# A change to a kernel

A Trainium2 kernel in raw Bass. Each change is traced through the code before it is run; then its result is given, and at the end why.

## The inputs

From the reference program:

~~~python
kernel_name = 'mk_hybrid_d1_jaxref_r8_8c681b'
~~~

The reference program's inputs, by name, type and shape:

~~~text
L0_attn_a_x: float32 [16, 256, 128]
L0_attn_a_gamma: float32 [1, 1, 128]
L0_attn_a_beta: float32 [1, 1, 128]
L0_attn_a_w_qkv: float32 [128, 384]
L0_attn_a_w_out: float32 [128, 128]
L0_attn_a_b_out: float32 [128]
L0_attn_b_w_qkv: float32 [384, 128]
L0_attn_b_b_qkv: float32 [384]
L0_attn_b_w_o: float32 [128, 128]
L0_attn_b_b_o: float32 [128]
L0_attn_b_w_iq: float32 [256, 128]
L0_attn_b_b_iq: float32 [256]
L0_attn_b_w_ik: float32 [64, 128]
L0_attn_b_b_ik: float32 [64]
L0_attn_b_w_iw: float32 [4, 128]
L0_attn_b_b_iw: float32 [4]
L0_ffn_Wr: float32 [128, 8]
L0_ffn_br: float32 [8]
L0_ffn_W1: float32 [8, 128, 512]
L0_ffn_b1: float32 [8, 512]
L0_ffn_W2: float32 [8, 512, 128]
L0_ffn_b2: float32 [8, 128]
~~~

## The kernel

This version passes the check below. Parts that the changes do not touch are left out, as marked.

~~~python
from contextlib import ExitStack
import numpy as np
import concourse.bass as bass
from concourse import mybir
F32 = mybir.dt.float32
BF16 = mybir.dt.bfloat16
I32 = mybir.dt.int32
U32 = mybir.dt.uint32
ALU = mybir.AluOpType
ACT = mybir.ActivationFunctionType
AX = mybir.AxisListType
P = 128
B, S, D = 16, 256, 128
C = S // P
T = B * C
TOKENS = B * S
HEADS, DIM_HEAD = 4, 32
IDX_HEADS, IDX_DIM, TOP_K = 4, 64, 32
E, F = 8, 512
FC = F // P
NT = T + E - 1
RAISED = {0: (1,), 1: (2, 3), 2: (4,), 3: (5,), 4: (6,), 5: (7,)}
SHIFTED = {0: (0,), 1: (1,), 2: (2, 3), 3: (4,), 4: (5,), 5: (6,), 6: (7,)}
TURN, HEAD = 8, 8
LIST, EXPERTS = 32, 20
TE_LEN = 48
EARLY = 24
EPS = 1e-5
ROW = 2 * D + 1
NEG = -3.0e38
KEEP_SLOTS, KEEP_ROUTE, KEEP_RANK, KEEP_GATHER, KEEP_STATS, KEEP_START = 22, 28, 8, 44, 14, 12
AHEAD = (3, 8)
MAGIC = 1.5 * 2.0**30
W1_AT, B1_AT, B2_AT, W2_AT = 0, F, F + FC, F + FC + D
W1_LEN, W_LEN = W2_AT, W2_AT + F
CONSTS = [("ident", P), ("blocks", P), ("ones", P), ("below", P), ("cos", S), ("sin", S), ("jth", TE_LEN),
          ("down", E), ("keep", E * T), ("step", E), ("part", 1)]
FIRST = 3 * P
CONST_AT, CONST_LEN = {}, 0
for _name, _len in CONSTS:
    CONST_AT[_name] = (CONST_LEN, CONST_LEN + _len)
    CONST_LEN += _len
def constant_table():
    half = D // 2
    inv = (1.0 / 10000.0 ** (np.arange(half, dtype=np.float32) / np.float32(half))).astype(np.float32)
    ang = (np.arange(S, dtype=np.float32)[:, None] * inv[None, :]).astype(np.float32)
    cos, sin = np.cos(ang).T, np.sin(ang).T
    rows = np.arange(P)
    t = {
        "ident": np.eye(P),
        "blocks": rows[:, None] // DIM_HEAD == rows[None, :] // DIM_HEAD,
        "below": np.where(rows[:, None] < rows[None, :], 0.0, -1.0),
        "ones": np.ones((P, P)),
        "cos": np.concatenate([cos, cos]),
        "sin": np.concatenate([-sin, sin]),
        "jth": np.broadcast_to(np.arange(TE_LEN) * P, (P, TE_LEN)),
        "down": np.broadcast_to(E - np.arange(E), (P, E)),
        "keep": np.broadcast_to(np.arange(E * T) % T != 0, (P, E * T)),
        "step": np.broadcast_to(np.arange(E) * P, (P, E)),
        "part": rows[:, None],
    }
    return np.concatenate([np.asarray(t[n], np.float32).reshape(P, -1) for n, _ in CONSTS], axis=1)
class Step:
    def __init__(self, base, unroll=1, turn=0):
        self.base, self.unroll, self.turn = base, unroll, turn
    def item(self, lag):
        return self.base - lag + self.unroll * self.turn
    def slot(self, lag, ring):
        return (self.base - lag) % ring
    def lap(self, lag, ring):
        return (self.base - lag) // ring + self.unroll // ring * self.turn
    def on(self, lag, items):
        return not isinstance(self.turn, int) or 0 <= self.base - lag < items
def steps(eng, items, lag, head, unroll, ahead=0):
    turns = (items - ahead - head) // unroll
    for s in range(head):
        yield Step(s)
    with eng.Fori(0, turns) as turn:
        for k in range(unroll):
            yield Step(head + k, unroll, turn)
    for s in range(head + turns * unroll, items + lag):
        yield Step(s)
def after(eng, sem, count):
    if not isinstance(count, int) or count > 0:
        eng.wait_ge(sem, count)
def alone(eng, sem, count, passed):
    if isinstance(count, int):
        after(eng, sem, count)
    else:
        eng.wait_ge(sem, count)
        eng.sem_inc(passed, 1)
def build(nc, x, w_attn, w_idx, w_experts, b1_cols, b2, w_router, cols, b_out, b_o, b_iw, b_r, consts, out):
    with ExitStack() as ctx:
        def sb(name, shape, dt=F32):
            return ctx.enter_context(nc.sbuf_tensor(name, shape, dt))
        def sem(name):
            return ctx.enter_context(nc.semaphore(name))
        def sems(name, n):
            return [sem(f"{name}{i}") for i in range(n)]
        bank = [ctx.enter_context(nc.psum_tensor(f"bank{i}", [P, 512], F32)) for i in range(8)]
        rows_dram = [nc.dram_tensor(f"rows{i}", [TOKENS, ROW], F32, kind="Internal").ap() for i in range(2)]
        x2_dram = nc.dram_tensor("x2", [TOKENS, D], F32, kind="Internal").ap()
        X = sb("X", [P, T, D])
        cst = sb("cst", [P, CONST_LEN])
        WE = sb("WE", [P, E, W_LEN])
        WA = sb("WA", [P, 4 * D])
        WR = sb("WR", [P, E])
        COL = sb("COL", [P, 10])
        WB = sb("WB", [P, 10 * D])
        WVO = sb("WVO", [P, D])
        bout_bc = sb("bout_bc", [P, D])
        bo_bc = sb("bo_bc", [P, D])
        bv_bc = sb("bv_bc", [P, D])
        bv_rep = sb("bv_rep", [P, P])
        biw_bc = sb("biw_bc", [P, IDX_HEADS])
        br_bc = sb("br_bc", [P, E])
        zero = sb("zero", [P, 1])
        exp0 = sb("exp0", [P, 1])
        far = sb("far", [P, 1])
        mhalf = sb("mhalf", [P, 2, T // 4])
        eps = sb("eps", [P, 2 * C])
        xf = [sb(f"xf{i}", [P, C, D]) for i in range(2)]
        xfT = [sb(f"xfT{i}", [P, S]) for i in range(2)]
        stat3 = sb("stat3", [P, C, 6])
        mv3 = [sb(f"mv3_{i}", [P, C, 2]) for i in range(2)]
        vpe3 = sb("vpe3", [P, C])
        rs3 = [sb(f"rs3_{i}", [P, C]) for i in range(2)]
        logits = sb("logits", [P, T, E])
        def const(name):
            a, b = CONST_AT[name]
            return cst[:, a:b]
        ident, ones = const("ident"), const("ones")
        mv1 = sb("mv1", [P, T, 2])
        stat1 = sb("stat1", [P, T, 6])
        v1 = sb("v1", [P, 2, T])
        r1 = sb("r1", [P, 2, T])
        xs = sb("xs", [P, 2, T])
        xa = [sb(f"xa{i}", [P, C, D]) for i in range(2)]
        xaT = [sb(f"xaT{i}", [P, S]) for i in range(4)]
        kneg = [sb(f"kneg{i}", [P, 1]) for i in range(2)]
        ekT = [sb(f"ekT{i}", [P, S]) for i in range(2)]
# ... lines 142 to 158 left out
        pb = sb("pb", [P, E])
        slot_tab = sb("slot_tab", [P, P, T], BF16)
        tile_tab = sb("tile_tab", [P, T, T], BF16)
        col128 = sb("col128", [P, T], BF16)
        tile_of = sb("tile_of", [P, T], BF16)
        place = sb("place", [P, T], BF16)
        oneh_slot = sb("oneh_slot", [P, P, T], BF16)
        is_tile = sb("is_tile", [P, T, T], BF16)
        oneh_tile = sb("oneh_tile", [P, 2, T, T], BF16)
# ... lines 168 to 179 left out
        G_RING = 4
# ... lines 181 to 222 left out
        for n in "ab":
            tails.append({k: sem(f"{n}t_{k}") for k in
                          ("x", "st", "xf", "T", "xfT", "R", "lg") + (("mv", "ve", "rs") if n == "a" else ())} | {
                          "store": sems(f"{n}t_store", 2), "rest": sem(f"{n}t_rest")})
        rt = {k: sem(f"r_{k}") for k in ("v", "sub", "exp", "exp0", "gate", "rank", "tot", "tab", "tiles", "part", "col", "slots",
                                        "inv", "idx", "te", "mask")}
        ffns = [{k: sem(f"f{n}_{k}") for k in
# ... lines 230 to 235 left out
        def xrows(dram, b, lo, hi):
            return dram[bass.ds(b * S, S), lo:hi].rearrange("(c p) d -> p c d", p=P)
        def tiles(b):
            return bass.ds(b * C, C)
        def late(b):
            return bank[2] if isinstance(b, int) and b >= B - 3 and b % 2 else bank[6]
        def loaded(engine, table, at, count, top):
            _, values = nc.values_load_multi_w_load_instructions(
                table[0:1, bass.ds(at, count)], engines=(engine,), min_val=0, max_val=top,
                skip_runtime_bounds_check_because="they were clamped when they were written")
            return values
        def incidences(eng, lag):
            yield from (Step(s) for s in range(NT + lag))
        def opens(st, lag):
            return st.base <= T and ((st.base - HEAD) % TURN == 0 or st.base == lag or st.base == T)
        block = ctx.enter_context(nc.Block())
        @block.sync
        def _(sp):
# ... lines 254 to 272 left out
            def store_rows(n, st, lag, x_of):
                t, dram = tails[n], rows_dram[n]
                b, r = st.item(lag), st.slot(lag, 2)
                sp.wait_ge(t["xf"], b + 1)
                sp.dma_start(xrows(dram, b, 0, D), xf[r][:, :, :]).then_inc(t["store"][r], 16)
                sp.wait_ge(t["x"], b + 1)
                sp.dma_start(xrows(dram, b, D, 2 * D), x_of(b, r)).then_inc(t["store"][r], 16)
            def store_gates(n):
                for k, (lo, hi) in enumerate(((0, EARLY), (EARLY, T))):
                    sp.wait_ge(rt["gate"], 2 * n + k + 1)
                    sp.dma_start(rows_dram[n][lo * P:hi * P, 2 * D:ROW].rearrange("(c p) d -> p c d", p=P),
                                 gate[:, lo:hi].unsqueeze(2), allow_slow_non_contiguous=True).then_inc(tails[n]["rest"], 16)
            for st in steps(sp, B, 0, 4, 2):
                store_rows(0, st, 0, lambda b, r: X[:, tiles(b), :])
# ... lines 287 to 298 left out
        def _(pool):
# ... lines 300 to 302 left out
            pool.memset(mhalf[:, :, :], -0.5).then_inc(c_half, 1)
            pool.iota(slot_tab[:, :, :], [[-1, P], [0, T]], base=-1, channel_multiplier=0,
                      allow_small_or_imprecise_dtypes=True).then_inc(rt["tab"], 1)
            pool.iota(tile_tab[:, :, :], [[1, T], [0, T]], base=0, channel_multiplier=0,
# ... lines 307 to 311 left out
            def deviations(g, lo=0, hi=per):
                cs = slice(g * per + lo, g * per + hi)
                pool.wait_ge(a_var, g + 1)
                pool.tensor_tensor(r1[:, :, cs], v1[:, :, cs], mhalf[:, :, lo:hi], ALU.pow).then_inc(a_pow, 1)
            deviations(0, 0, C)
            deviations(0, C)
            def rstd(t, vpe, mv, rs, b, r):
                pool.wait_ge(t["mv"], b + 1)
                after(pool, t["rs"], b)
                pool.tensor_tensor(vpe[:, :], mv[r][:, :, 1], eps[:, 0:C], ALU.add).then_inc(t["ve"], 1)
                pool.wait_ge(t["ve"], b + 1)
                after(pool, t["xf"] if "xf" in t else t["xb"], b - 1)
                pool.tensor_tensor(rs[r][:, :], vpe[:, :], mhalf[:, 0, 0:C], ALU.pow).then_inc(t["rs"], 1)
            for st in steps(pool, B, 3, 7, 4, ahead=1):
                for g in RAISED.get(st.base, ()):
                    deviations(g)
                if st.on(1, B):
# ... lines 329 to 331 left out
                    pool.tensor_tensor(xres[r][:, :, :], xres[r][:, :, :],
                                       bout_bc[:, :].unsqueeze(1).to_broadcast([P, C, D]), ALU.add).then_inc(a_xres, 1)
                if st.on(3, B):
                    rstd(tails[0], vpe3, mv3, rs3, st.item(3), st.slot(3, 2))
# ... lines 336 to 357 left out
            def gather_x(b):
                r = b % 2
                after(pool, b_["x"][r], 16 * C * (b // 2))
                for c in range(C):
                    t = b * C + c
                    pool.indirect_dma_start(X[:, t, :], None, x2_dram,
                                            bass.IndirectOffsetOnAxis(ap=pidx[:, t:t + 1], axis=0)
                                            ).then_inc(b_["x"][r], 16)
            def inverse_std(u):
                r = u % 2
                lo, hi = (0 if u + 2 < B else C), (2 * C if u >= 2 else C)
                pool.wait_ge(b_["mv"], u + 3)
                after(pool, b_["xb"], min(u + 1, B))
                after(pool, tails[1]["xf"], u - 3)
                pool.tensor_tensor(vpe2[r][:, lo:hi], mv2[r][:, lo:hi, 1], eps[:, lo:hi], ALU.add).then_inc(b_["ve"], 1)
                pool.wait_ge(b_["ve"], u + 3)
                pool.tensor_tensor(rs2[r][:, lo:hi], vpe2[r][:, lo:hi], mhalf[:, 0, lo:hi], ALU.pow).then_inc(b_["rs"], 1)
            def add_heads(b, r, c):
                pool.wait_ge(b_["prt"], C * b + c + 1)
                after(pool, b_["s1"], C * (b - 1))
                pool.tensor_tensor(head_sum[r][:, c, :], part[r][:, c, 0, :], part[r][:, c, 1, :],
                                   ALU.add).then_inc(b_["hs"], 1)
# ... lines 380 to 387 left out
            for s in range(B + 2):
                b, r = s, s % 2
                if b < B:
                    after(pool, tails[1]["xf"], b - 2)
                    pool.wait_ge(b_["pje"], 8 * b + 7)
                    pool.tensor_tensor(qk[r][:, 0:2, :], qk[r][:, 0:2, :], const("cos").unsqueeze(1).to_broadcast([P, 2, S]),
                                       ALU.mult).then_inc(b_["rp"], 1)
                    pool.tensor_tensor(qk[r][:, 2:4, :], qk[r][:, 2:4, :], const("sin").unsqueeze(1).to_broadcast([P, 2, S]),
                                       ALU.mult).then_inc(b_["rp"], 1)
                    add_heads(b, r, 0)
                    pool.wait_ge(b_["rp"], 2 * (b + 1))
                    after(pool, b_["S"], C * (b - 1))
                    pool.tensor_tensor(qr[r][:, :, :], qk[r][:, 0:2, :], qk[r][:, 2:4, :], ALU.add).then_inc(b_["qr"], 1)
                    add_heads(b, r, 1)
                inverse_std(s)
                if b + 3 < B:
                    gather_x(b + 3)
                if b < B:
                    after(pool, tails[1]["xf"], b - 1)
                    pool.wait_ge(b_["xb"], b + 1)
                    pool.tensor_tensor(X[:, b * C:(b + 1) * C, :], X[:, b * C:(b + 1) * C, :],
                                       bo_bc[:, :].unsqueeze(1).to_broadcast([P, C, D]), ALU.add).then_inc(b_["xo"], 1)
            experts_pool(1)
        @block.tensor
        def _(pe):
            def router(n, b, r, where, spare=0):
                t = tails[n]
                pe.wait_ge(t["xfT"], b + 1)
                after(pe, t["lg"], b - spare)
                for c in range(C):
                    mm = pe.matmul(where[:, c * E:(c + 1) * E], xfT[r][:, c * P:(c + 1) * P], WR[:, :], start=True, stop=True)
                mm.then_inc(t["R"], 1)
            def keep_clock(count, where):
                for i in range(count):
                    pe.transpose(where, ident, ident)
            def turn_xf(n, b, r, where, spare=0):
                t = tails[n]
                pe.wait_ge(t["xf"], b + 1)
                after(pe, t["xfT"], b - spare)
                after(pe, t["lg"], b - spare)
                for c in range(C):
                    mm = pe.transpose(where[:, c * P:(c + 1) * P], xf[r][:, c, :], ident)
                mm.then_inc(t["T"], 1)
            pe.wait_ge(ld_c, 48)
            keep_clock(KEEP_START, bank[7][:, 0:P])
            for st in steps(pe, B, 6, 7, 4, ahead=1):
                b, r = st.item(0), st.slot(0, 2)
                if st.on(0, B):
                    pe.wait_ge(a_xa, b + 1)
                    after(pe, a_xaT, b)
                    for c in range(C):
                        mm = pe.transpose(bank[2][:, c * P:(c + 1) * P], xa[r][:, c, :], ident)
                    mm.then_inc(a_T, 1)
                if st.on(1, B):
                    p, q = st.item(1), st.slot(1, 2)
                    pe.wait_ge(a_exp, p + 1)
                    after(pe, a_ek, p)
                    for c in range(C):
                        mm = pe.transpose(bank[5][:, c * P:(c + 1) * P], ekT[q][:, c * P:(c + 1) * P], ident)
                    mm.then_inc(a_ekT, 1)
                if st.on(2, B):
                    p, q = st.item(2), st.slot(2, 2)
                    pe.wait_ge(a_cm, p + 1)
                    pe.matmul(bank[3][:, D:2 * D], cm[q][:, :], WA[:, 3 * D:4 * D], start=True, stop=True).then_inc(a_G, 1)
                if st.base == 6:
                    pe.wait_ge(ld_w, 64)
                if st.base >= B + 2:
                    if st.on(5, B):
                        keep_clock(3, bank[1][:, 0:P])
                        turn_xf(0, st.item(5), st.slot(5, 2), late(st.item(5)), 1)
                if st.on(6, B):
                    router(0, st.item(6), st.slot(6, 2), late(st.item(6))[:, S:S + C * E],
                           int(st.base >= B + 4))
                if st.on(0, B):
                    k = st.slot(0, 4)
                    pe.wait_ge(a_xaT, b + 1)
                    after(pe, a_exp, b)
                    pe.matmul(bank[0][:, 0:S], WA[:, D:2 * D], xaT[k][:, :], start=True, stop=True).then_inc(a_K, 1)
                    after(pe, a_va, b)
                    for c in range(C):
                        mm = pe.matmul(bank[1][:, c * D:(c + 1) * D], xaT[k][:, c * P:(c + 1) * P],
                                       WA[:, 2 * D:3 * D], start=True, stop=True)
                    mm.then_inc(a_V, 1)
                if st.on(2, B):
                    p, q = st.item(2), st.slot(2, 2)
                    pe.wait_ge(a_Gs, p + 1)
                    after(pe, a_Hs, p)
                    pe.matmul(bank[7][:, 0:D], WA[:, 0:D], Gs[q][:, :], start=True, stop=True).then_inc(a_H, 1)
                if st.on(5, B) and st.base < B + 2:
                    turn_xf(0, st.item(5), st.slot(5, 2), bank[6])
                if st.on(1, B):
                    p, q = st.item(1), st.slot(1, 2)
                    pe.wait_ge(a_ek, p + 1)
                    pe.wait_ge(a_va, p + 1)
                    after(pe, a_Gs, p)
                    for c in range(C):
                        mm = pe.matmul(bank[3][:, 0:D], va[q][:, c, :], ek[q][:, c, :], start=(c == 0), stop=(c == C - 1))
                    mm.then_inc(a_ctx, 1)
                if st.on(2, B):
                    p, q = st.item(2), st.slot(2, 2)
                    pe.wait_ge(a_Hs, p + 1)
                    after(pe, tails[0]["x"], p)
                    for c in range(C):
                        mm = pe.matmul(bank[4][:, c * D:(c + 1) * D], xaT[st.slot(2, 4)][:, c * P:(c + 1) * P], Hs[q][:, :],
                                       start=True, stop=True)
                    mm.then_inc(a_out, 1)
            def route_tensor(n):
                keep_clock(KEEP_RANK, bank[1][:, 0:P])
                pe.wait_ge(rt["rank"], n + 1)
                pe.matmul(bank[0][:, 0:E], const("below"), incl[:, :, T - 1], start=True, stop=True)
                pe.matmul(bank[0][:, E:2 * E], ones, incl[:, :, T - 1], start=True, stop=True).then_inc(rt["tot"], 1)
                if n == 0:
                    pe.wait_ge(ld_wb, 48)
                    pe.wait_ge(b_["row"], 1)
                    pe.matmul(bank[3][:, 0:D], bv_rep[:, :], WB[:, 7 * D:8 * D], start=True, stop=True)
                    pe.matmul(bank[4][:, 0:D], WB[:, 8 * D:9 * D], WB[:, 7 * D:8 * D], start=True, stop=True).then_inc(b_["wvo"], 1)
                keep_clock(KEEP_SLOTS, bank[2][:, 0:P])
                pe.wait_ge(rt["part"], n + 1)
                pe.wait_ge(rt["col"], n + 1)
                for c in range(T):
                    if c % (T // 2) == 0:
                        pe.wait_ge(rt["slots"], 2 * n + c // (T // 2) + 1)
                    mm = pe.matmul(bank[1][:, 0:2 * T].rearrange("p (a j) -> p a j", a=2), oneh_slot[:, :, c],
                                   oneh_tile[:, :, :, c], start=(c == 0), stop=(c == T - 1))
                mm.then_inc(rt["inv"], 1)
                keep_clock(KEEP_ROUTE, bank[2][:, 0:P])
            def experts_tensor(n):
                f = ffns[n]
                pe.wait_ge(rt["te"], n + 1)
                for s in range(NT + 2):
                    st = Step(s)
                    if s == 0:
                        tile = loaded(mybir.EngineType.PE, ti, 0, LIST, T - 1)
                        expert = loaded(mybir.EngineType.PE, te, 0, EXPERTS, E - 1)
                    if s - 1 == LIST:
                        tile = loaded(mybir.EngineType.PE, ti, LIST, NT - LIST, T - 1)
                    if s - 2 == EXPERTS:
                        expert = loaded(mybir.EngineType.PE, te, EXPERTS, NT - EXPERTS, E - 1)
                    if st.on(0, T):
                        j, r = st.item(0), st.slot(0, 2)
                        g = st.slot(0, G_RING)
                        pe.wait_ge(f["g"][g], 16 * (st.lap(0, G_RING) + 1))
                        after(pe, f["xgT"], j - 1)
                        pe.transpose(bank[6 + r][:, 0:P], xg[:, j, 0:D], ident).then_inc(f["T"], 1)
                    if st.on(1, NT):
                        j, r = st.item(1), st.slot(1, 2)
                        pe.wait_ge(f["xgT"], min(j + 1, T))
                        pe.wait_ge(f["w1"], j + 1)
                        after(pe, f["hA"], 2 * (j - 1))
                        after(pe, f["hV"], 2 * (j - 1))
                        moving = xgT[:, bass.ds(tile[(s - 1) % LIST], 1), :].rearrange("p a d -> p (a d)")
                        for k in range(FC):
                            mm = pe.matmul(bank[r + 2 * (k // 2)][:, k % 2 * P:(k % 2 + 1) * P],
                                           w1[st.slot(1, 4)][:, k * P:(k + 1) * P], moving, start=True, stop=True)
                            if k % 2:
                                mm.then_inc(f["H"], 1)
                    if st.on(2, NT):
                        j, r = st.item(2), st.slot(2, 2)
                        pe.wait_ge(f["hA"], 2 * (j + 1))
                        pe.wait_ge(f["hV"], 2 * (j + 1))
                        after(pe, f["yb"], j - 1)
                        for k in range(FC):
                            mm = pe.matmul(bank[4 + r][:, 0:D], hT[r][:, k, :],
                                           WE[:, bass.ds(expert[(s - 2) % EXPERTS], 1), W2_AT + k * D:W2_AT + (k + 1) * D
                                              ].rearrange("p a d -> p (a d)"), start=(k == 0), stop=(k == FC - 1))
                        mm.then_inc(f["Y"], 1)
            route_tensor(0)
            experts_tensor(0)
            pe.wait_ge(ffns[0]["y"], NT)
            pe.wait_ge(b_["vo"], 2)
            keep_clock(KEEP_GATHER, bank[4][:, 0:P])
            pe.wait_ge(b_["x"][0], 16 * C)
            keep_clock(KEEP_STATS, bank[4][:, 0:P])
            def turn_rows(b, r):
                pe.wait_ge(b_["xb"], b + 1)
                for c in range(C):
                    mm = pe.transpose(bank[4][:, c * P:(c + 1) * P], xb[r][:, c, :], ident)
                mm.then_inc(b_["T"], 1)
            turn_rows(0, 0)
            for st in (Step(s) for s in range(B + 4)):
                def project(pair):
                    b, r = st.item(0), st.slot(0, 2)
                    after(pe, b_["pje"], 8 * b + 2 * (pair - 1))
                    for i in (2 * pair, 2 * pair + 1):
                        to = bank[2 + pair % 2][:, i % 2 * S:(i % 2 + 1) * S]
                        if i < 7:
                            mm = pe.matmul(to, WB[:, i * D:(i + 1) * D], xbT[r][:, :], start=True, stop=True)
                        else:
                            for c in range(C):
                                mm = pe.matmul(to[:, c * D:(c + 1) * D], xbT[r][:, c * P:(c + 1) * P], WVO[:, :],
                                               start=True, stop=True)
                    mm.then_inc(b_["pj"], 1)
                def turn_probabilities(b, r, c):
                    pe.wait_ge(b_["exp"], C * b + c + 1)
                    for k in range(C):
                        mm = pe.transpose(bank[4][:, c * S + k * P:c * S + (k + 1) * P], pr[r][:, c, k * P:(k + 1) * P], ident)
                    return mm
                def index_scores(c):
                    b, r = st.item(0), st.slot(0, 2)
                    for h in range(IDX_HEADS):
                        lo = IDX_DIM * (h % 2)
                        if h < 2:
                            after(pe, b_["rel"], 2 * (C * b + c - 1) + h + 1)
                        mm = pe.matmul(bank[h % 2][:, h // 2 * S:(h // 2 + 1) * S],
                                       iq[r][lo:lo + IDX_DIM, h // 2, c * P:(c + 1) * P], ik[r][lo:lo + IDX_DIM, :],
                                       start=True, stop=True)
                        if h >= 2:
                            mm.then_inc(b_["idx"], 1)
                if st.on(4, B):
                    after(pe, tails[1]["x"], min(st.item(3) + 1, B) if st.base >= B else st.item(3) + 1)
                    router(1, st.item(4), st.slot(4, 2), bank[7][:, S:S + C * E])
                if st.on(0, B):
                    pe.wait_ge(b_["xbT"], st.item(0) + 1)
                    project(0)
                    project(1)
                    project(2)
                if st.base == B + 1:
                    keep_clock(10, bank[2][:, 0:P])
                if st.on(2, B):
                    b, r = st.item(2), st.slot(2, 2)
                    after(pe, b_["prT"], b)
                if st.on(0, B):
                    project(3)
                if st.on(2, B):
                    turn_probabilities(b, r, 0)
                    turn_probabilities(b, r, 1).then_inc(b_["PT"], 1)
                if st.on(0, B):
                    b, r = st.item(0), st.slot(0, 2)
                    after(pe, tails[1]["xfT"], b - 3)
                    for c in range(C):
                        mm = pe.matmul(bank[5][:, S + c * IDX_HEADS:S + (c + 1) * IDX_HEADS], xbT[r][:, c * P:(c + 1) * P],
                                       WB[:, 9 * D:9 * D + IDX_HEADS], start=True, stop=True)
# ... lines 620 to 653 left out
            def xf_out(n, b, r, where):
                t = tails[n]
                act.wait_ge(t["T"], b + 1)
                after(act, t["R"], b - 1)
                act.activation(xfT[r][:, :], where, ACT.Copy).then_inc(t["xfT"], 1)
            def logits_out(n, b, where):
                t = tails[n]
                act.wait_ge(t["R"], b + 1)
                act.activation(logits[:, tiles(b), :], where.rearrange("p (c e) -> p c e", c=C), ACT.Copy).then_inc(t["lg"], 1)
            def route_exp(n, k):
                lo, hi = ((0, EARLY), (EARLY, T))[k]
                act.wait_ge(rt["sub"], 2 * n + k + 1)
                act.activation(r_b[:, lo:hi, :], r_a[:, lo:hi, :], ACT.Exp).then_inc(rt["exp"], 1)
# ... lines 667 to 716 left out
            def route_scalar(n):
                if n == 0:
                    act.wait_ge(b_["wvo"], 1)
                    act.activation(bv_bc[:, :], bank[3][:, 0:D], ACT.Copy).then_inc(b_["row"], 1)
                    act.activation(WVO[:, :], bank[4][:, 0:D], ACT.Copy).then_inc(b_["vo"], 1)
                act.wait_ge(rt["tiles"], n + 1)
                act.activation(oneh_tile[:, 0, :, :], is_tile[:, :, :], ACT.Copy, scale=const("part")).then_inc(rt["part"], 1)
# ... lines 724 to 729 left out
                def copy_weights(j):
                    if j % LIST == 0:
                        expert[:] = loaded(mybir.EngineType.Activation, te, j, min(LIST, NT - j), E - 1)
                    after(act, f["y"], j - 3)
                    act.activation(w1[j % 4][:, :], WE[:, bass.ds(expert[j % LIST], 1), 0:W1_LEN
                                                       ].rearrange("p a w -> p (a w)"), ACT.Copy).then_inc(f["w1"], 1)
# ... lines 736 to 758 left out
            def normalise_b(st, lag):
                b, r = st.item(lag), st.slot(lag, 2)
                act.wait_ge(b_["nb"], b + 1)
                after(act, b_["T"], b - 1)
                for c in range(C):
                    at = bass.ds(b * C + c, 1)
                    ins = act.activation(xb[r][:, c, :], X[:, at, :].rearrange("p a d -> p (a d)"), ACT.Identity,
                                         scale=rs2[r][:, c:c + 1], bias=nb[r][:, c:c + 1])
                ins.then_inc(b_["xb"], 1)
            def turned(b, r):
                act.wait_ge(b_["T"], b + 1)
                after(act, b_["idx"], 2 * C * (b - 1))
                act.activation(xbT[r][:, :], bank[4][:, 0:S], ACT.Copy).then_inc(b_["xbT"], 1)
# ... lines 772 to 775 left out
                def projected(pair, which=(0, 1)):
                    act.wait_ge(b_["pj"], 5 * b + pair + 1)
                    for i in (2 * pair + w for w in which):
                        src = bank[2 + pair % 2][:, i % 2 * S:(i % 2 + 1) * S]
                        if i == 3:
                            after(act, b_["qr"], b - 1)
                        if i < 7:
                            dst = iq[r][:, i, :] if i < 2 else ik[r][:, :] if i == 2 else qk[r][:, (0, 2, 1, 3)[i - 3], :]
                            act.activation(dst, src, ACT.Identity, bias=COL[:, 2 + i:3 + i]).then_inc(b_["pje"], 1)
                        else:
                            after(act, b_["PV"], C * (b - 2))
                            act.activation(vb[st.slot(0, 3)][:, :, :], src.rearrange("p (c d) -> p c d", c=C), ACT.Copy).then_inc(b_["pje"], 1)
# ... lines 788 to 843 left out
        def _(dve):
            def stats(t, x_of, stat, mv, b, r, free, count):
                spread(t, x_of, stat)
                aggregate(t, stat, mv, b, r, free, count)
            def spread(t, x_of, stat):
                for c in range(C):
                    ins = dve.bn_stats(stat[:, c, :], x_of(c))
                ins.then_inc(t["st"], 1)
            def aggregate(t, stat, mv, b, r, free, count):
                alone(dve, t["st"], b + 1, passed["dve"])
                alone(dve, free, count, passed["dve"])
                for c in range(C):
                    ins = dve.bn_aggr(mv[r][:, c, :], stat[:, c, :])
                ins.then_inc(t["mv"], 1)
            def normalise(t, key, x_of, dst, mv, rs, b, r):
                dve.wait_ge(t["rs"], b + 1)
                dve.wait_ge(t["mv"], b + 1)
                for c in range(C):
                    ins = dve.tensor_scalar(dst[:, c, :], x_of(c), mv[r][:, c, 0:1], rs[r][:, c:c + 1],
                                            ALU.subtract, ALU.mult)
                ins.then_inc(t[key], 1)
            def one_tile(b, c):
                return X[:, bass.ds(b * C + c, 1), :].rearrange("p a d -> p (a d)")
            per = T // 8
            def coefficients(g):
                cs = slice(g * per, (g + 1) * per)
                dve.wait_ge(a_pow, g + 2)
                dve.tensor_scalar(xs[:, 0, cs], r1[:, 0, cs], 1.0, None, ALU.add)
                dve.scalar_tensor_tensor(xs[:, 1, cs], mv1[:, cs, 0], -1.0, r1[:, 0, cs], ALU.mult, ALU.mult).then_inc(a_coef, 1)
            def variances(g):
                cs = slice(g * per, (g + 1) * per)
                dve.wait_ge(ld_x[g // 2], 16)
                for c in range(g * per, (g + 1) * per):
# ... lines 877 to 882 left out
                dve.wait_ge(a_stat, 2 * g + 2)
                dve.tensor_scalar(v1[:, 0, cs], mv1[:, cs, 1], EPS, None, ALU.add)
                dve.tensor_scalar(v1[:, 1, cs], mv1[:, cs, 1], 1.0 + EPS, EPS * EPS, ALU.mult, ALU.add).then_inc(a_var, 1)
            def twice_normal(b, r):
                after(dve, a_T, b - 1)
                for c in range(C):
                    at = bass.ds(b * C + c, 1)
                    ins = dve.tensor_scalar(xa[r][:, c, :], one_tile(b, c), mv1[:, at, 0], r1[:, 1, at],
                                            ALU.subtract, ALU.mult)
                ins.then_inc(a_xa, 1)
            links = [0]
            def link(ins):
                links[0] += 1
                ins.then_inc(rt["v"], 1)
                dve.wait_ge(rt["v"], links[0])
            v = lambda k: r_m[:, k, :]
            def route_differences(n, k):
                lo, hi = ((0, EARLY), (EARLY, T))[k]
                every = lambda a: a[:, lo:hi].unsqueeze(2).to_broadcast([P, hi - lo, E])
                dve.wait_ge(tails[n]["lg"], hi // C)
                link(dve.tensor_tensor(r_a[:, lo:hi, :], logits[:, lo:hi, :],
                                       br_bc[:, :].unsqueeze(1).to_broadcast([P, hi - lo, E]), ALU.add))
                link(dve.tensor_reduce(v(0)[:, lo:hi], r_a[:, lo:hi, :], AX.X, ALU.max))
                dve.tensor_tensor(r_a[:, lo:hi, :], r_a[:, lo:hi, :], every(v(0)), ALU.subtract).then_inc(rt["sub"], 1)
            def route_choices(n, k):
                lo, hi = ((0, EARLY), (EARLY, T))[k]
                every = lambda a: a[:, lo:hi].unsqueeze(2).to_broadcast([P, hi - lo, E])
                dve.wait_ge(rt["exp"], 2 * n + k + 1)
                link(dve.scalar_tensor_tensor(r_c[:, lo:hi, :], r_b[:, lo:hi, :], exp0[:, :],
                                              const("down").unsqueeze(1).to_broadcast([P, hi - lo, E]), ALU.is_equal, ALU.mult))
                link(dve.tensor_reduce(v(1)[:, lo:hi], r_c[:, lo:hi, :], AX.X, ALU.max))
                link(dve.tensor_tensor(oh[:, :, lo:hi].rearrange("p e t -> p t e"), r_c[:, lo:hi, :], every(v(1)), ALU.is_equal))
            def route_gates(n, k):
                lo, hi = ((0, EARLY), (EARLY, T))[k]
                link(dve.tensor_reduce(v(2)[:, lo:hi], r_b[:, lo:hi, :], AX.X, ALU.add))
                after(dve, tails[0]["rest"], 32 * n)
                dve.reciprocal(gate[:, lo:hi], v(2)[:, lo:hi]).then_inc(rt["gate"], 1)
            variances(0)
            dve.wait_ge(a_pow, 1)
            twice_normal(0, 0)
            dve.wait_ge(ld_c, 48)
            for st in steps(dve, B, 4, 7, 4, ahead=1):
                b, r = st.item(0), st.slot(0, 2)
                if st.base == 0:
                    variances(1)
                for g in SHIFTED.get(st.base, ()):
                    coefficients(g)
                if st.on(2, B):
                    p, q = st.item(2), st.slot(2, 2)
                    dve.wait_ge(a_exp, p + 1)
                    after(dve, a_Gs, p - 1)
                    dve.reciprocal(einv[q][:, :], esum[st.slot(2, 4)][:, :]).then_inc(a_einv, 1)
                if st.on(3, B):
                    n, m = st.item(3), st.slot(3, 2)
                    alone(dve, tails[0]["x"], n + 1, passed["dve"])
                    alone(dve, tails[0]["mv"], n, passed["dve"])
                    spread(tails[0], lambda c: one_tile(n, c), stat3)
                if st.on(2, B):
                    dve.wait_ge(a_G, p + 1)
                    dve.wait_ge(a_einv, p + 1)
                    after(dve, a_H, p - 1)
                    dve.tensor_scalar(Gs[q][:, :], bank[3][:, D:2 * D], einv[q][:, :], float(DIM_HEAD) ** -0.5,
                                      ALU.mult, ALU.mult).then_inc(a_Gs, 1)
                if st.on(3, B):
                    aggregate(tails[0], stat3, mv3, n, m, tails[0]["xf"], n - 1)
                if st.on(0, B):
                    dve.wait_ge(a_K, b + 1)
                    after(dve, a_exp, b - 1)
                    dve.tensor_reduce(kneg[r][:, :], bank[0][:, 0:S], AX.X, ALU.max, negate=True).then_inc(a_kneg, 1)
                if st.on(-1, B):
                    twice_normal(st.item(-1), st.slot(-1, 2))
                if st.base == 0:
                    variances(2)
                    variances(3)
                if st.on(4, B):
                    n, m = st.item(4), st.slot(4, 2)
                    after(dve, tails[0]["store"][m], 32 * st.lap(4, 2))
                    after(dve, tails[0]["T"], n - 1)
                    normalise(tails[0], "xf", lambda c: one_tile(n, c), xf[m], mv3, rs3, n, m)
                if st.on(1, B):
                    p, q = st.item(1), st.slot(1, 2)
                    dve.wait_ge(a_ctx, p + 1)
                    after(dve, a_G, p - 1)
                    dve.tensor_tensor(cm[q][:, :], bank[3][:, 0:D], const("blocks"), ALU.mult).then_inc(a_cm, 1)
                if st.base == 1:
                    variances(4)
                if st.base == B + 1:
                    dve.wait_ge(ld_wb, 48)
                    dve.wait_ge(rt["exp0"], 1)
                    route_differences(0, 0)
                if st.on(2, B):
                    p, q = st.item(2), st.slot(2, 2)
                    dve.wait_ge(a_out, p + 1)
                    dve.wait_ge(a_xres, p + 1)
                    dve.tensor_tensor(X[:, tiles(p), :], bank[4][:, 0:S].rearrange("p (c d) -> p c d", c=C),
                                      xres[q][:, :, :], ALU.add).then_inc(tails[0]["x"], 1)
                if st.base in (2, 3, 4):
                    variances(st.base + 3)
            def route_vector(n):
                route_differences(n, 1)
                route_choices(n, 1)
                dve.tensor_tensor_scan(incl[:, :, :].rearrange("p e t -> p (e t)"), const("keep"),
                                       oh[:, :, :].rearrange("p e t -> p (e t)"), 0.0, ALU.mult, ALU.add).then_inc(rt["rank"], 1)
                route_gates(n, 1)
                over_t = lambda a: a.unsqueeze(2).to_broadcast([P, E, T])
                dve.wait_ge(rt["tot"], n + 1)
                link(dve.tensor_tensor_scan(cum[:, :], ones[:, 0:E], bank[0][:, E:2 * E], 0.0, ALU.mult, ALU.add))
                link(dve.tensor_tensor(pb[:, :], cum[:, :], bank[0][:, 0:E], ALU.add))
                link(dve.tensor_tensor(rr[:, :, :], incl[:, :, :], over_t(pb[:, :]), ALU.add))
                link(dve.tensor_tensor(rr[:, :, :], rr[:, :, :], oh[:, :, :], ALU.mult))
                link(dve.tensor_reduce(v(3), rr[:, :, :].rearrange("p e t -> p t e"), AX.X, ALU.add))
                link(dve.tensor_scalar(v(4), v(3), -(P / 2 + 0.5), MAGIC, ALU.add, ALU.add))
                link(dve.tensor_scalar(tile_of[:, :], v(4), MAGIC, 1.0 / P, ALU.subtract, ALU.mult))
                if n == 0:
                    dve.wait_ge(rt["tab"], 4)
                dve.tensor_tensor(is_tile[:, :, :], tile_tab[:, :, :], tile_of[:, :].unsqueeze(1).to_broadcast([P, T, T]),
                                  ALU.is_equal).then_inc(rt["tiles"], 1)
                link(dve.scalar_tensor_tensor(place[:, :], v(4), MAGIC, v(3), ALU.subtract, ALU.subtract))
                dve.wait_ge(rt["tiles"], n + 1)
                dve.tensor_tensor(oneh_tile[:, 1, :, :], is_tile[:, :, :], col128[:, :].unsqueeze(1).to_broadcast([P, T, T]),
                                  ALU.mult).then_inc(rt["col"], 1)
                for g in range(2):
                    cs = slice(g * T // 2, (g + 1) * T // 2)
                    dve.tensor_tensor(oneh_slot[:, :, cs], slot_tab[:, :, cs], place[:, cs].unsqueeze(1).to_broadcast([P, P, T // 2]),
                                      ALU.is_equal).then_inc(rt["slots"], 1)
                first = lambda a: a.unsqueeze(1).to_broadcast([P, TE_LEN, E - 1])
                last = lambda a: a.unsqueeze(2).to_broadcast([P, TE_LEN, E - 1])
                link(dve.tensor_scalar(edge[:, :], cum[:, :], -(P / 2 - 0.5), MAGIC, ALU.add, ALU.add))
                link(dve.tensor_scalar(edge[:, :], edge[:, :], MAGIC - P, float(TOKENS), ALU.subtract, ALU.min))
                link(dve.tensor_tensor(edge[:, :], edge[:, :], const("step"), ALU.add))
                link(dve.tensor_tensor(after_e[:, :, :], last(const("jth")), first(edge[:, 0:E - 1]), ALU.is_ge))
                link(dve.tensor_reduce(te_f[:, :], after_e[:, :, :], AX.X, ALU.add))
                link(dve.scalar_tensor_tensor(ti_f[:, :], const("jth"), 1.0 / P, te_f[:, :], ALU.mult, ALU.subtract))
                dve.tensor_copy(te[:, :], te_f[0:1, :])
                dve.tensor_scalar(ti[:, :], ti_f[0:1, :], float(T - 1), None, ALU.min).then_inc(rt["te"], 1)
                dve.wait_ge(rt["inv"], n + 1)
                link(dve.tensor_reduce(idxf[:, :], bank[1][:, 0:2 * T].rearrange("p (a j) -> p j a", a=2), AX.X, ALU.add))
                dve.tensor_copy(gidx[:, :], idxf[:, :]).then_inc(rt["idx"], 1)
                link(dve.tensor_scalar(slot_f[:, :], ti_f[:, :], float(P), const("part"), ALU.mult, ALU.add))
                link(dve.tensor_tensor(after_e[:, :, :], last(slot_f[:, :]), first(cum[:, 0:E - 1]), ALU.is_ge))
                link(dve.tensor_reduce(es_f[:, :], after_e[:, :, :], AX.X, ALU.add))
                dve.tensor_tensor(mine[:, :], es_f[:, :], te_f[:, :], ALU.is_equal).then_inc(rt["mask"], 1)
                if n == 0:
                    dve.tensor_scalar(pidx[:, :], v(3), -1.0, None, ALU.add).then_inc(rt["mask"], 1)
            def experts_vector(n):
                f = ffns[n]
                dve.wait_ge(rt["mask"], 2 * n + (2 if n == 0 else 1))
                dve.wait_ge(rt["te"], n + 1)
                tile = loaded(mybir.EngineType.DVE, ti, 0, LIST, T - 1)
                for st in incidences(dve, 2):
                    s = st.base
                    if s - 2 == LIST:
                        tile = loaded(mybir.EngineType.DVE, ti, s - 2, min(LIST, NT - (s - 2)), T - 1)
                    if st.on(2, NT):
                        j, r = st.item(2), st.slot(2, 2)
                        at = bass.ds(tile[(s - 2) % LIST], 1)
                        dve.wait_ge(f["H"], 2 * (j + 1))
                        after(dve, f["y"], j - 1)
                        dve.tensor_tensor(gm[r][:, :], xg[:, at, 2 * D:ROW].rearrange("p a d -> p (a d)"),
                                          mine[:, bass.ds(j, 1)], ALU.mult).then_inc(f["gm"], 1)
                    if st.on(1, NT):
                        j, r = st.item(1), st.slot(1, 2)
                        dve.wait_ge(f["w1"], j + 1)
                        dve.wait_ge(f["H"], 2 * (j + 1))
                        after(dve, f["Y"], j - 1)
                        for k in range(FC // 2, FC):
                            dve.tensor_scalar(hT[r][:, k, :], bank[2 + r][:, k % 2 * P:(k % 2 + 1) * P],
                                              w1[st.slot(1, 4)][:, B1_AT + k:B1_AT + k + 1], 0.0,
                                              ALU.add, ALU.max).then_inc(f["hV"], 1)
                    if st.on(2, NT):
                        j, r = st.item(2), st.slot(2, 2)
                        dve.wait_ge(f["Y"], j + 1)
                        dve.tensor_tensor(yb[r][:, :], bank[4 + r][:, 0:D], w1[st.slot(2, 4)][:, B2_AT:B2_AT + D],
                                          ALU.add).then_inc(f["yb"], 1)
                        dve.wait_ge(f["gm"], j + 1)
                        dve.wait_ge(f["yb"], j + 1)
                        after(dve, f["y"], j)
                        acc = xg[:, at, D:2 * D].rearrange("p a d -> p (a d)")
                        dve.scalar_tensor_tensor(acc, yb[r][:, :], gm[r][:, :], acc, ALU.mult, ALU.add).then_inc(f["y"], 1)
            route_choices(0, 0)
            route_gates(0, 0)
            route_vector(0)
            experts_vector(0)
            scale = float(D) ** -0.5
            def spread_x2(st):
                b, r = st.item(-2), st.slot(-2, 2)
                alone(dve, b_["x"][r], 16 * C * (st.lap(-2, 2) + 1), passed["dve"])
                alone(dve, b_["mv"], b, passed["dve"])
                for c in range(C):
                    dve.bn_stats(stat2[:, c, :], one_tile(b, c)).then_inc(b_["st"], 1)
            def spread_x3(st):
                b = st.item(2)
                alone(dve, tails[1]["x"], b + 1, passed["dve"])
                for c in range(C):
                    dve.bn_stats(stat2[:, C + c, :], one_tile(b, c)).then_inc(tails[1]["st"], 1)
            def aggregate_both(st):
                u, r = st.item(0), st.slot(0, 2)
                after(dve, tails[1]["xf"], u - 3)
                if st.on(-2, B):
                    alone(dve, b_["st"], C * (u + 3), passed["dve"])
                if st.on(2, B):
                    alone(dve, tails[1]["st"], C * (u - 1), passed["dve"])
                for c in range(2 * C):
                    if st.on(-2, B) if c < C else st.on(2, B):
                        ins = dve.bn_aggr(mv2[r][:, c, :], stat2[:, c, :])
                ins.then_inc(b_["mv"], 1)
            def shifts(st, lag):
                b, r = st.item(lag), st.slot(lag, 2)
                dve.wait_ge(b_["rs"], b + 1)
                after(dve, b_["xb"], b - 1)
                dve.scalar_tensor_tensor(nb[r][:, :], mv2[r][:, 0:C, 0], -1.0, rs2[r][:, 0:C],
                                         ALU.mult, ALU.mult).then_inc(b_["nb"], 1)
            def index_weights(b, r):
                dve.wait_ge(b_["pj"], 5 * (b + 1))
                dve.tensor_tensor(iw[r][:, :, :], bank[5][:, S:S + C * IDX_HEADS].rearrange("p (c h) -> p c h", c=C),
                                  biw_bc[:, :].unsqueeze(1).to_broadcast([P, C, IDX_HEADS]), ALU.add).then_inc(b_["iwe"], 1)
            def attended(st):
                b, r = st.item(2), st.slot(2, 2)
                dve.wait_ge(b_["exp"], C * (b + 1))
                after(dve, tails[1]["x"], b)
                dve.reciprocal(pinv[:, :], psm[r][:, :]).then_inc(b_["pinv"], 1)
                dve.wait_ge(b_["pinv"], b + 1)
                dve.wait_ge(b_["PV"], C * (b + 1))
                dve.wait_ge(b_["xo"], b + 1)
                for c in range(C):
                    ins = dve.scalar_tensor_tensor(one_tile(b, c), bank[7][:, c * D:(c + 1) * D], pinv[:, c:c + 1],
                                                   one_tile(b, c), ALU.mult, ALU.add)
                ins.then_inc(tails[1]["x"], 1)
            def xf_b(st):
                b, r = st.item(3), st.slot(3, 2)
                after(dve, tails[1]["T"], b - 1)
                after(dve, tails[1]["store"][r], 32 * st.lap(3, 2))
                dve.wait_ge(b_["rs"], b + 5)
                u = (st.base - 1) % 2
                for c in range(C):
                    ins = dve.tensor_scalar(xf[r][:, c, :], one_tile(b, c), mv2[u][:, C + c, 0:1], rs2[u][:, C + c:C + c + 1],
                                            ALU.subtract, ALU.mult)
                ins.then_inc(tails[1]["xf"], 1)
# ... lines 1121 to 1126 left out
                def add_third(b, r, c):
                    dve.wait_ge(b_["hs"], C * b + c + 1)
                    dve.scalar_tensor_tensor(wk[r][:, c, :], rel[r][:, c, 2, :], iw[r][:, c, 2:3], head_sum[r][:, c, :],
                                             ALU.mult, ALU.add).then_inc(b_["s1"], 1)
                def add_fourth(c):
                    dve.wait_ge(b_["s1"], C * b + c + 1)
                    dve.scalar_tensor_tensor(wk[r][:, c, :], rel[r][:, c, 3, :], iw[r][:, c, 3:4], wk[r][:, c, :],
                                             ALU.mult, ALU.add).then_inc(b_["wk"], 1)
                def mask_logits(c):
                    alone(dve, b_["pen"], C * p + c + 1, passed["dve"])
                    alone(dve, b_["S"], C * (p + 1), passed["dve"])
                    alone(dve, b_["PT"], p - 1, passed["dve"])
                    dve.tensor_tensor_reduce(lg[q][:, c, :], bank[6][:, c * S:(c + 1) * S], pen[:, c, :], -scale, 3.0e38,
                                             ALU.add, ALU.min, lmin[q][:, c:c + 1]).then_inc(b_["ttr"], 1)
# ... lines 1141 to 1187 left out
def kernel(**inputs):
# ... lines 1189 to 1191 left out
    def row(v):
        return np.ascontiguousarray(v).reshape(1, -1)
# ... lines 1194 to 1225 left out
    aps = {k: nc.dram_tensor(k, v.shape, mybir.dt.from_np(v.dtype), kind="ExternalInput").ap() for k, v in arrays.items()}
    out = nc.dram_tensor("out", (TOKENS, D), F32, kind="ExternalOutput").ap()
# ... lines 1228 to 1231 left out
~~~

## The check

Each version is built for the chip and then run in the instruction-level simulator with its race detector on. The run must end, and the outputs must be finite and agree with the reference within bounds. A version can fail by a data race, a semaphore race, a deadlock, NaN or inf, wrong values, a read of memory that it has not written, or a refusal by the build. The simulator fills memory that was never written with NaN and refuses most reads of bytes that still belong to an earlier tile.

## Change 1, to the kernel above

~~~diff
--- before.py
+++ after.py
@@ -506,7 +506,7 @@
                 pe.wait_ge(rt["col"], n + 1)
                 for c in range(T):
                     if c % (T // 2) == 0:
-                        pe.wait_ge(rt["slots"], 2 * n + c // (T // 2) + 1)
+                        pe.wait_ge(rt["slots"], 4 * n + c // (T // 4) + 1)
                     mm = pe.matmul(bank[1][:, 0:2 * T].rearrange("p (a j) -> p a j", a=2), oneh_slot[:, :, c],
                                    oneh_tile[:, :, :, c], start=(c == 0), stop=(c == T - 1))
                 mm.then_inc(rt["inv"], 1)
@@ -1001,9 +1001,9 @@
                 dve.wait_ge(rt["tiles"], n + 1)
                 dve.tensor_tensor(oneh_tile[:, 1, :, :], is_tile[:, :, :], col128[:, :].unsqueeze(1).to_broadcast([P, T, T]),
                                   ALU.mult).then_inc(rt["col"], 1)
-                for g in range(2):
-                    cs = slice(g * T // 2, (g + 1) * T // 2)
-                    dve.tensor_tensor(oneh_slot[:, :, cs], slot_tab[:, :, cs], place[:, cs].unsqueeze(1).to_broadcast([P, P, T // 2]),
+                for g in range(4):
+                    cs = slice(g * T // 4, (g + 1) * T // 4)
+                    dve.tensor_tensor(oneh_slot[:, :, cs], slot_tab[:, :, cs], place[:, cs].unsqueeze(1).to_broadcast([P, P, T // 4]),
                                       ALU.is_equal).then_inc(rt["slots"], 1)
                 first = lambda a: a.unsqueeze(1).to_broadcast([P, TE_LEN, E - 1])
                 last = lambda a: a.unsqueeze(2).to_broadcast([P, TE_LEN, E - 1])
~~~

### Trace

1. The diff, in order.
   - Hunk 1, `route_tensor`: the threshold on semaphore `rt["slots"]` changes from `2 * n + c // (T // 2) + 1` to `4 * n + c // (T // 4) + 1`. The guard `if c % (T // 2) == 0:` is unchanged context. The matmuls behind it read `oneh_slot[:, :, c]` and `oneh_tile[:, :, :, c]` and write `bank[1][:, 0:2 * T]`.
   - Hunk 2, `route_vector`: the writer of `oneh_slot` (SBUF, BF16, [128, 128, 32]) goes from two pieces to four, each with one increment of `rt["slots"]`.

2. Sizes: `C = 256 // 128 = 2`, `T = 16 * 2 = 32`, so `T // 2 = 16` and `T // 4 = 8`. The slice `g * T // 4` is evaluated as `(g * 32) // 4 = 8g`. The pieces are columns 0-7, 8-15, 16-23 and 24-31, so every column is written once. The output is [128, 128, 8], `slot_tab[:, :, cs]` has that shape, and `place[:, cs].unsqueeze(1).to_broadcast([P, P, T // 4])` also gives [128, 128, 8]. All operands remain BF16 in SBUF on the Vector engine, so legality does not change.

3. Semaphore totals: layer n = 0 raises `rt["slots"]` from 0 to 4, and n = 1 raises it from 4 to 8. The largest threshold in layer 0 is `0 + 16 // 8 + 1 = 3`, and in layer 1 it is `4 + 2 + 1 = 7`. Could a wait be unreachable? No: 3 ≤ 4 and 7 ≤ 8. The increments all come from one engine, and no printed line clears the semaphore.

4. Matmul loop by hand, n = 0.
   - c = 0: `0 % 16 == 0`, so the wait is for 1. Piece 0 (columns 0-7) has landed.
   - c = 1 to 7: no wait is issued, and the columns lie in piece 0, which is covered.
   - c = 8: `8 % 16 = 8`, so no wait is issued. The matmul reads `oneh_slot[:, :, 8]`, which belongs to piece 1 and is announced only by value 2.
   - c = 9 to 15: the same, with nothing covering them.
   - c = 16: the wait is for `16 // 8 + 1 = 3`. Columns 16-23 are covered, and so are 8-15, but those were already read.
   - c = 24 to 31: no wait is issued. These need value 4, which no matmul in this loop waits for.

5. Does some other wait order piece 1 ahead of c = 8? Before the loop stand `pe.wait_ge(rt["part"], n + 1)` and `pe.wait_ge(rt["col"], n + 1)`. `rt["col"]` is incremented by the `oneh_tile[:, 1, :, :]` multiply, which the Vector engine issues before every slot piece. `rt["part"]` comes from the Scalar engine after `rt["tiles"]`, which is earlier still. Neither implies a slot piece. The two `keep_clock` calls around the loop are transposes into `bank[2]` and carry no semaphore. Nothing closes the suspicion.

6. Could timing hide it? Piece 1 has 128 * 8 = 1024 elements per partition on the Vector engine. The Trainium skill's tensor engine page puts back-to-back matmuls at about N cycles; with N = 64 moving columns, eight of them take well under a microsecond. The Vector instruction, at one or two elements per cycle at 0.96 GHz, takes about half a microsecond or more. The tensor engine therefore plausibly reaches column 8 while piece 1 is being written. In any case the engines are independent and only a semaphore orders them, so the pair stays unordered on every schedule.

7. Reuse across layers: could layer 1's writes to `oneh_slot` overtake layer 0's matmuls? The Vector engine passes `dve.wait_ge(rt["inv"], n + 1)` in layer 0, and `rt["inv"]` is raised by the last matmul, so that direction closes. In layer 1 the thresholds 5 and 7 again leave columns 8-15 and 24-31 unguarded, where stale layer 0 one-hots could be read.

8. Other symptoms of the same fault: in layer 0 the uncovered columns may still hold unwritten NaN, and a matmul that reads them then would be an unwritten read. That depends on the interleaving, whereas the missing order does not.

9. Weighing: slices, shapes and reachability hold. The guard kept a stride of 16 columns while the producer now signals every 8, so half of the columns are read by TensorE without order against the Vector write. A data race on `oneh_slot` is expected at c = 8 of the first routing pass. An unwritten read would be a secondary face of it.

Verdict before the run: it fails with a data race (chance of passing: 3 in 100).

### Result

The version failed with a data race.

~~~text
RaceCondition: Single-core race (core 0)
READ(oneh_slot) without proper synchronization with prior op WRITE(oneh_slot) which is DVE instruction #333, but this READ is only synchronized with DVE instructions through #332.
Prior Instruction I-10970 : DVE TensorTensor out=[dt.bfloat16@oneh_slot_set+8:[[4096, 128], [32, 128], [1, 8]]] in=[dt.bfloat16@slot_tab_set+8:[[4096, 128], [32, 128], [1, 8]], dt.bfloat16@place_set+8:[[32, 128], [0, 128], [1, 8]]] op=AluOpType.is_equal  update:S[r_slots]++1
Current Instruction I-2022 :  PE Matmult out=[dt.float32@bank1_set:[[512, 128], [1, 64]]] in=[dt.bfloat16@oneh_tile_set+8:[[2048, 128], [32, 64]], dt.bfloat16@oneh_slot_set+8:[[4096, 128], [32, 128]]] start_tensor_calc=False stop_tensor_calc=False tile_size=(128, 128) tile_position=(0, 0) 
~~~

## Trying a fix

Step 4 found this fault: at c = 8 the guard `c % (T // 2)` issues no wait. The message's read of `oneh_slot` at +8 is that matmul, ordered through DVE #332 (piece 0), while #333 writes piece 1, columns 8-15. The guard has to test every `T // 4` columns.

~~~diff
--- before.py
+++ after.py
@@ -506,5 +506,5 @@
                 pe.wait_ge(rt["col"], n + 1)
                 for c in range(T):
-                    if c % (T // 2) == 0:
+                    if c % (T // 4) == 0:
                         pe.wait_ge(rt["slots"], 4 * n + c // (T // 4) + 1)
                     mm = pe.matmul(bank[1][:, 0:2 * T].rearrange("p (a j) -> p a j", a=2), oneh_slot[:, :, c],
~~~

The waits now stand at c = 0, 8, 16 and 24 for 1, 2, 3 and 4 in layer 0, and for 5 to 8 in layer 1. Each covers exactly the piece that its eight matmuls read, and the four increments per layer reach every threshold. Reuse across layers stays ordered through `rt["inv"]`. The small remaining risk is a left-out line that counts on `rt["slots"]` with the old total of two per layer. Chance of passing: 93 in 100.

The patched version passed the check.

The pass confirms that the one guard closes the race, and that no second fault fails the check behind it; the patched version was not run on a chip. The patch cures the fault: each piece is awaited before its first read, and the four pieces stay. It adds two waits per layer and orders nothing beyond the reads that need it. The left-out lines that the forecast named as a risk did not fail the check.

## Why change 1 failed

The deciding rule is from the Trainium skill's architecture page: the engines run in parallel and synchronize only through semaphores. Before the change, two pieces of 16 columns matched two waits, one every 16 columns, so each piece was awaited before its first read. A chip could read stale or unwritten one-hots in the failing version; not run.

The trace in hindsight. The verdict was right, by the true cause. Steps 4 and 5 decided it and hold: step 4 found the missing wait, and step 5 closed the alternatives. Step 6 is a plausibility estimate that leaves out the weight loads, and the finding does not rest on it. The unguarded columns 24-31 of steps 4 and 7 follow from the code but are not named in the message; the patched version covers them. The NaN of step 8 was not seen in any run. The finding rested on no left-out line.

To carry over. When a producer is split into more pieces with one increment each, recount both the wait's threshold and the guard that decides at which iterations the wait is issued, and check that every piece is awaited before its first read.
